# A change to a kernel

A Trainium2 kernel in raw Bass. Each change is traced through the code before it is run; then its result is given, and at the end why.

## The inputs

From the reference program:

~~~python
kernel_name = 'mk_early_fusion_d1_tok_img768_r4_62c36d'
~~~

The reference program's inputs, by name, type and shape:

~~~text
x: float32 [4, 32, 128, 128]
txt: float32 [4, 128, 192]
L0_tok_conv_w: float32 [128, 32, 8, 8]
L0_tok_conv_b: float32 [128]
L0_tok_ln1_g: float32 [2, 128]
L0_tok_ln1_b: float32 [2, 128]
L0_tok_qkv_w: float32 [2, 128, 1536]
L0_tok_out_w: float32 [2, 512, 128]
L0_tok_out_b: float32 [2, 128]
L0_tok_ln2_g: float32 [2, 128]
L0_tok_ln2_b: float32 [2, 128]
L0_tok_ff1_w: float32 [2, 128, 512]
L0_tok_ff1_b: float32 [2, 512]
L0_tok_ff2_w: float32 [2, 512, 128]
L0_tok_ff2_b: float32 [2, 128]
L0_tok_lnf_g: float32 [128]
L0_tok_lnf_b: float32 [128]
L0_tok_head_w: float32 [128, 192]
L0_tok_head_b: float32 [192]
L0_attn_g: float32 [512, 512]
L0_attn_attention_mask: float32 [1, 512]
L0_attn_Wq: float32 [192, 192]
L0_attn_bq: float32 [192]
L0_attn_Wv: float32 [192, 192]
L0_attn_bv: float32 [192]
L0_ffn_norm_scale: float32 [192]
L0_ffn_gate_w: float32 [16, 192]
L0_ffn_gate_b: float32 [16]
L0_ffn_mlp1_w: float32 [16, 768, 192]
L0_ffn_mlp1_b: float32 [16, 768]
L0_ffn_mlp2_w: float32 [16, 192, 384]
L0_ffn_mlp2_b: float32 [16, 192]
~~~

## The kernel

This version passes the check below. Parts that the changes do not touch are left out, as marked.

~~~python
import concourse.bass as bass
from concourse import mybir
from contextlib import ExitStack
import math
P = 128
NB, NPIX, D, KT = 4, 256, 128, 16
NT_IMG = NB * NPIX // P
LAYERS, INNER, HD, MLP = 2, 512, 64, 512
NPAIR = INNER // P
C, NH, DH = 192, 12, 16
NT = 12
KEYB = 12
QS = 1536
CB = C - P
QG = 4
QW = QS // QG
STK = 52
STKW = 64
ROW2 = 64
E, TOPK, FF = 16, 4, 384
BUCKET = QS + P
BIAS_BANK = (3, 4, 5, 0, 1, 2)
SPARE = E * BUCKET
MT = (TOPK * QS - E) // P + E
NSPARE = MT - TOPK * NT
# ... lines 26 to 29 left out
W1C = 2 * FF + FF
HROW = P // 2
DUMP = NT * P
LANE = [("conv", 0)]
for _l in range(LAYERS):
    LANE += [(_s, _l) for _s in ("T", "A", "Q", "B", "K", "W", "C", "T", "D1", "D2")]
LANE += [("T", LAYERS), ("H", 0), ("PT", 0), ("PP", 0)]
FIRST_LANE = LANE + [("S0", 0), ("S1", 0), ("S2", 0)]
TEXT_LANE = [("N", 0), ("PT", 0), ("PP", 0)]
# ... lines 39 to 46 stand in the diff
TOK_ACC = sum(ACC_JOBS.get(_s, 0) for _s, *_ in schedule())
def fusion_kernel(nc, patches, conv_w, cols, rows, qkv_w, out_w, ff1_w, ff2_w, head_w, txt,
                  wqv_a, wqv_b, gate_a, gate_b, nscale, w1_a, w1_b, w2, b2, out, xs):
    f32, f16, i32, u32 = mybir.dt.float32, mybir.dt.float16, mybir.dt.int32, mybir.dt.uint32
    ALU, ACT, AX = mybir.AluOpType, mybir.ActivationFunctionType, mybir.AxisListType
    ctx = ExitStack()
    with ctx:
        def sb(name, shape, dt=f32):
            return ctx.enter_context(nc.sbuf_tensor(name, shape, dt))
        def sem(name):
            return ctx.enter_context(nc.semaphore(name))
        ps = ctx.enter_context(nc.psum_tensor("ps", [P, 8 * 512], f32))
        def bank(i):
            return ps[:, i * 512:(i + 1) * 512]
        big = sb("big", [P, E * 2 * 768 + E * 3 * C])
        at = [0]
        def carve(n):
            at[0] += n
            return big[:, at[0] - n:at[0]]
        patch_sb = [carve(KT * NPIX).rearrange("p (k n) -> p k n", k=KT) for _ in range(NB)]
        convw_sb = carve(KT * D).rearrange("p (k d) -> p k d", k=KT)
        qkvw_sb = carve(LAYERS * 3 * INNER).rearrange("p (l n) -> p l n", l=LAYERS)
# ... lines 69 to 77 left out
        kT, qT = [[image_sb[b][:, i, :].rearrange("p (h n) -> p h n", h=NPAIR) for b in range(NB)] for i in (2, 3)]
        at[0] = 0
        v_perm = carve(NT * C).rearrange("p (t c) -> p t c", t=NT)
        w2_sb = carve(E * 3 * C)
# ... lines 82 to 87 stand in the diff
        t_row = carve(RW)
        mid = sb("mid", [P, 8448 + NH * STKW])
        probs = [mid[:, i * QS:(i + 1) * QS] for i in range(3)]
        ab = mid[:, 3 * QS:5 * QS].bitcast(f16)
# ... lines 92 to 101 stand in the diff
        ctx_w = mid[:, 4096:6144].rearrange("p (b k d) -> p b k d", b=NB, k=NPAIR)
        wqva_sb = mid[:, 6144:6528]
        wqvb_sb = mid[0:CB + 1, 6528:6912]
        hnT_both = mid[:, 6912:7424].rearrange("p (s n) -> p s n", s=2)
        hnT = [hnT_both[:, s, :] for s in range(2)]
        h_nrm = [mid[:, 7424 + 192 * i:7616 + 192 * i] for i in range(2)]
        rows_sb = mid[:, 7808:7808 + 5 * D]
# ... lines 109 to 125 left out
        v_dram = nc.dram_tensor("v_dram", (QS, C), f32, kind="Internal").ap()
        w1_cat = nc.dram_tensor("w1_cat", (E * P, W1C), f32, kind="Internal").ap()
        odd_sum = nc.dram_tensor("odd_sum", (DUMP + P, C), f32, kind="Internal").ap()
        sums = (out, odd_sum)
        h_res = sb("h_res", [P, NT, C])
# ... lines 131 to 137 stand in the diff
        zero_rows = sb("zero_rows", [P, RW])
        gatea_sb = sb("gatea_sb", [P, E])
        gateb_sb = sb("gateb_sb", [CB + 1, E])
# ... lines 141 to 184 left out
        slot_f = gd
        wexp = sb("wexp", [P, TOPK])
# ... lines 187 to 194 stand in the diff
        consts_ready = sem("consts_ready")
        pool_step = sem("pool_step")
        dve_step = sem("dve_step")
        acc_ready, acc_taken = sem("acc_ready"), sem("acc_taken")
# ... lines 199 to 202 left out
        trk_ready, trk_taken = sem("trk_ready"), sem("trk_taken")
        ctxw_ready, ctxw_taken = sem("ctxw_ready"), sem("ctxw_taken")
        mv_ready, rstd_ready = sem("mv_ready"), sem("rstd_ready")
        y_ready = sem("y_ready")
# ... lines 207 to 213 stand in the diff
        oacc_ready = sem("oacc_ready")
        onrm_ready, h_ready = sem("onrm_ready"), sem("h_ready")
# ... lines 216 to 219 left out
        base_ready = sem("base_ready")
        plan_cols_ready, plan_ready = sem("plan_cols_ready"), sem("plan_ready")
        spare_zero, buckets_zero = sem("spare_zero"), sem("buckets_zero")
        x_in, x_read = [sem(f"x_in{q}") for q in range(NW)], sem("x_read")
        b2_in, x_copied = sem("b2_in"), sem("x_copied")
        b1_in, b1_psum, b1_ready = sem("b1_in"), sem("b1_psum"), sem("b1_ready")
        w1_in, w1_joined = [sem(f"w1_in{q}") for q in range(NW)], sem("w1_joined")
        xT_ready = sem("xT_ready")
        h_done, glu_ready, lin_ready, sig_ready = sem("h_done"), sem("glu_ready"), sem("lin_ready"), sem("sig_ready")
        prod_ready, actv_ready = sem("prod_ready"), sem("actv_ready")
        y_psum, y_sb = sem("y_psum"), sem("y_sb")
        y_ready2, y_out = sem("y_ready2"), [sem("y_out0"), sem("y_out1")]
        zero_sums, sums_joined = sem("zero_sums"), sem("sums_joined")
        gd_ready, wexp_ready, token_ready = sem("gd_ready"), sem("wexp_ready"), sem("token_ready")
# ... lines 234 to 243 stand in the diff
                eng.wait_ge(consts_ready, NCONST)
            eng.wait_ge(s, value)
        class Chain:
            def __init__(self, eng, s):
                self.eng, self.sem, self.base, self.n = eng, s, 0, 0
            def __call__(self, ins, held=False):
                self.n += 1
                ins.then_inc(self.sem, 1)
# ... lines 252 to 258 stand in the diff
        def _(sp):
            for k in range(0, KT, KT // 4):
# ... lines 261 to 268 stand in the diff
                                (headb_sb, rows[:, 5 * D:5 * D + C].broadcast_to([P, C]), headb_in)):
                sp.dma_start(dst, src).then_inc(s, 16)
            for dst, src in ((wqva_sb, wqv_a), (wqvb_sb, wqv_b), (gatea_sb[:], gate_a), (gateb_sb[:], gate_b),
                             (nscale_sb[:], nscale.broadcast_to([P, C]))):
                sp.dma_start(dst, src).then_inc(small_in, 16)
            for b in range(NB):
                sp.dma_start(h_res[:, 3 * b + 2, :], txt[b]).then_inc(small_in, 16)
            sp.wait_ge(pool_step, 1)
            sp.dma_start(xs[SPARE:SPARE + NSPARE * P, :].rearrange("(t p) c -> p t c", p=P),
                         zero_rows[:].unsqueeze(1).broadcast_to([P, NSPARE, RW])).then_inc(spare_zero, 16)
            sp.dma_start(odd_sum.rearrange("(t p) c -> p t c", p=P),
                         zero_rows[:, 0:C].unsqueeze(1).broadcast_to([P, NT + 1, C])).then_inc(zero_sums, 16)
            sp.wait_ge(spare_zero, 16)
# ... lines 282 to 291 stand in the diff
                        sp.dma_start(v_rows[:, t, :], qv[:, t, C:2 * C]).then_inc(v_out, 16)
                        sent += 1
                    if b is not None:
                        sp.wait_ge(v_out, 16 * sent)
                        ps_ = slice(b * (P // NB), (b + 1) * (P // NB))
# ... lines 297 to 313 stand in the diff
                    sp.wait_ge(h_done, j * 2 - (2 * NW - 2))
                row = sp.value_load(exrow_i[0:1, bass.ds(j, 1)], min_val=0, max_val=(E - 1) * P)
                sp.dma_start(w1_tile[q], w1_cat[bass.ds(row, P), :]).then_inc(w1_in[q], 16)
            def load_rows(j, q):
                if not isinstance(j, int) or j >= NW:
                    sp.wait_ge(x_read, j - (NW - 1))
                    sp.wait_ge(x_copied, j - (NW - 1))
                row = sp.value_load(row_i[0:1, bass.ds(j, 1)], min_val=0, max_val=SPARE + (NSPARE - 1) * P)
                sp.dma_start(xt[q], xs[bass.ds(row, P), :]).then_inc(x_in[q], 16)
            load_weights(0, 0)
            sp.wait_ge(rows_out, 16 * (TOPK * NT + 1))
# ... lines 325 to 334 left out
                load_weights(j, j % NW)
        @block.gpsimd
# ... lines 337 to 349 stand in the diff
            nc.gpsimd.memset(zero_rows[:], 0.0).then_inc(consts_ready, 1)
            nc.gpsimd.memset(phalf[:], 0.5).then_inc(consts_ready, 1)
            nc.gpsimd.memset(nhalf[:], -0.5).then_inc(consts_ready, 1)
            nc.gpsimd.memset(mid[:, 2048:4096], 0.0).then_inc(consts_ready, 1)
            nc.gpsimd.memset(seen[:], 0.0).then_inc(consts_ready, 1)
            nc.gpsimd.memset(euler[:], math.e).then_inc(consts_ready, 1)
            for dst, pat, per_partition in ((iota_e, [[1, E]], 0), (bucket0, [[BUCKET, E]], 0), (token_no, [[P, NT]], 1)):
                nc.gpsimd.iota(dst[:], pattern=pat, base=0, channel_multiplier=per_partition,
                               allow_small_or_imprecise_dtypes=True).then_inc(consts_ready, 1)
            for i, dst in enumerate((hnT[0], hnT[1], tT)):
                pool.wait_ge(consts_ready, NCONST - 3 + i)
                nc.gpsimd.memset(dst[CB:CB + 1, P:2 * P], 1.0).then_inc(consts_ready, 1)
            pool.wait_ge(consts_ready, NCONST)
# ... lines 363 to 365 left out
            pool.wait_ge(rows_in, 16)
            def ln_rstd(i, n):
                pool.wait_ge(mv_ready, i + 1)
                step(nc.gpsimd.tensor_scalar(vps[:, 0:n], mv[:, 0:n, 1], 1e-5, None, ALU.add))
                nc.gpsimd.tensor_tensor(rstd[:, 0:n], vps[:, 0:n], nhalf[:, 0:n], ALU.pow).then_inc(rstd_ready, 1)
            def norm_root(n):
                pool.wait_ge(ss_ready, n + 1)
                nc.gpsimd.tensor_tensor(nrm[:], ss[:], phalf[:, 0:NH], ALU.pow).then_inc(nrm_ready, 1)
# ... lines 374 to 382 stand in the diff
                    norm_root(1)
                if stage == "T" and l < LAYERS:
                    pool.wait_ge(y_ready, t_norm[b])
                    off = D * (1 + l) if before_attention[b] else D * (3 + l)
                    before_attention[b] = not before_attention[b]
                    x = x_res[:, 2 * b:2 * b + 2, :]
                    nc.gpsimd.tensor_tensor(x, x, rows_sb[:, off:off + D].unsqueeze(1).broadcast_to([P, 2, D]),
                                            ALU.add).then_inc(xbias_ready, 1)
# ... lines 391 to 401 left out
            pool.wait_ge(acc_taken, TOK_ACC)
# ... lines 403 to 405 left out
            def head_v(n, r):
                nc.gpsimd.tensor_copy(vhead[r][:, :, 0:DH], v_perm[:, :, bass.ds(n * DH, DH)]).then_inc(vhead_ready, 1)
            def route(r, par):
                pool.wait_ge(onrm_ready, r + 1)
                hr = h_res[:, bass.ds(r, 1), :].rearrange("p a c -> p (a c)")
                nc.gpsimd.tensor_tensor(hr, hr, o_nrm[:], ALU.add).then_inc(h_ready, 1)
            def route2(r, par):
# ... lines 413 to 419 left out
                nc.gpsimd.tensor_tensor(hr, hr, ln[:], ALU.add).then_inc(base_ready, 1)
# ... lines 421 to 441 left out
            pool.wait_ge(v_in, 16 * NB)
# ... lines 443 to 450 left out
                    assert step.n == POOL_STEPS, step.n
# ... lines 452 to 458 stand in the diff
            route(NT - 1, 1)
# ... lines 460 to 469 left out
            def add_rows(j, q, before):
# ... lines 471 to 474 left out
                nc.gpsimd.indirect_dma_start(
                    sums[r], bass.IndirectOffsetOnAxis(ap=tok_idx[q], axis=0), yt[q], None,
                    compute_op=ALU.add).then_inc(y_out[r], 16)
# ... lines 478 to 498 left out
            pool.dma_start(out[0:DUMP, :].rearrange("(a b) c -> a (b c)", b=6),
                           odd_sum[0:DUMP, :].rearrange("(a b) c -> a (b c)", b=6),
                           max_dma_last_dim=4608, accum_op=ALU.add).then_inc(sums_joined, 16)
            pool.wait_ge(sums_joined, 16)
        @block.tensor
        def _(pe):
            acc, acts, kts = [0], [0], [0]
            def acc_job():
                if acc[0] >= 2:
                    pe.wait_ge(acc_taken, acc[0] - 1)
                acc[0] += 1
                return bank((acc[0] - 1) % 2)
            def act_job():
                if acts[0] >= 2:
                    pe.wait_ge(act_taken, acts[0] - 1)
# ... lines 514 to 546 stand in the diff
                        for k in range(KT):
                            last = nc.tensor.matmul(o, patch_sb[b][:, k, s * P:s * P + P], convw_sb[:, k, :],
                                                    start=(k == 0), stop=(k == KT - 1))
# ... lines 550 to 557 left out
                if stage == "A":
                    if b == 0 and l == 0:
                        pe.wait_ge(qkvw_in, 16)
# ... lines 561 to 657 left out
                if stage == "PT":
                    pe.wait_ge(y_ready, norm_of[tiles])
# ... lines 660 to 665 left out
                if stage == "PP":
                    pe.wait_ge(small_in, 16 * 9)
                    pe.wait_ge(act_taken, pt_of[tiles])
                    for s in range(2):
# ... lines 670 to 680 stand in the diff
            SETS = [ps[:, 0:QS], ps[:, QS:2 * QS]]
            oacc = bank(6)
            def scores(n_par, kb, s):
# ... lines 684 to 690 left out
                last.then_inc(scores_ready, 1)
            def weighted(n, par, kb):
                if kb == 0:
                    pe.wait_ge(vhead_ready, n + 1)
                    pe.wait_ge(oacc_ready, n)
                pe.wait_ge(probs_ready, n * KEYB + (kb + 1))
                for g in range(QG):
                    last = nc.tensor.matmul(oacc[32 * g:32 * g + 32, 0:QW], vhead[par][:, kb, :],
                                            probs[kb % 3][:, g * QW:(g + 1) * QW], start=(kb == 0),
# ... lines 700 to 706 stand in the diff
                last.then_inc(tr_ready, 1)
            def t_transpose(r, par, job):
                pe.wait_ge(tr_taken, job)
                pe.wait_ge(t_ready, r + 1)
                nc.tensor.transpose(b7[:, 0:P], t_row[:, 0:P], ident[:])
                nc.tensor.transpose(b7[0:CB, P:2 * P], t_row[:, P:C], ident[:]).then_inc(tr_ready, 1)
            def logits(job):
                pe.wait_ge(tr_taken, job)
                nc.tensor.matmul(b7[:, 0:E], tT[:, 0:P], gatea_sb[:], start=True, stop=False)
                nc.tensor.matmul(b7[:, 0:E], tT[0:CB + 1, P:2 * P], gateb_sb[:], start=False, stop=True).then_inc(tr_ready, 1)
            def ranks(r, job):
                pe.wait_ge(tr_taken, job)
                pe.wait_ge(mask_ready, r + 1)
                nc.tensor.matmul(b7[:, 0:E], tri[:], mask[:], start=True, stop=False)
                nc.tensor.matmul(b7[:, 0:E], ones16[:], seen[:], start=False, stop=True).then_inc(tr_ready, 1)
            def counts(job):
                pe.wait_ge(tr_taken, job)
# ... lines 724 to 760 stand in the diff
                for p in (0, 1):
                    pe_head(i * 2 + (1 + p), i * 2 + p, 1 - p, False, False)
# ... lines 763 to 786 left out
            nc.tensor.transpose(ps[0:E, (NT - 1) * P:NT * P], comb_all[:, NT - 1, :], ident[:]).then_inc(combT_psum, 1)
# ... lines 788 to 790 left out
            pe.wait_ge(tr_taken, base + 5)
            pe.wait_ge(plan_cols_ready, 1)
# ... lines 793 to 799 stand in the diff
            def x_transpose(j, q, n_loaded):
                pe.wait_ge(x_in[q], n_loaded)
                o = bank(7 * (q % 2))
                nc.tensor.transpose(o[:, 0:P], xt[q][:, 0:P], ident[:])
                nc.tensor.transpose(o[:, P:2 * P], xt[q][:, P:2 * P], ident[:]).then_inc(x_read, 1)
            def mlp1(j, q, n_loaded, narrow_first=False):
# ... lines 806 to 811 left out
                def wide(begins, ends):
# ... lines 813 to 819 left out
                def narrow(begins, ends):
# ... lines 821 to 866 left out
        def _(act):
# ... lines 868 to 873 left out
            kts, trks, acc, half = 0, 0, 0, {}
            for stage, l, b, tiles in schedule():
                if stage == "T":
# ... lines 877 to 879 left out
                    src = act_job()
                    nc.scalar.activation(yT[:, b * NPIX:(b + 1) * NPIX], src[:, 0:NPIX], ACT.Identity,
                                         bias=cols_sb[:, o:o + 1], scale=cols_sb[:, g:g + 1]).then_inc(act_taken, 1)
                if stage == "A":
# ... lines 884 to 891 left out
                    for t in (2 * b, 2 * b + 1):
                        src = act_job()
# ... lines 894 to 902 left out
                if stage == "D1":
                    for hp in range(2):
                        src = act_job()
# ... lines 906 to 910 left out
                if stage == "PT":
                    src = act_job().rearrange("p (s n) -> p s n", s=2)
# ... lines 913 to 980 left out
        def _(dve):
# ... lines 982 to 1002 left out
            b7 = bank(7)
            b7h = bank(7).bitcast(f16)
# ... lines 1005 to 1008 left out
            def pairs(ap):
                return ap.rearrange("p (j i) c -> p i j c", i=2)
            def halves(ap):
                return ap.rearrange("p (i j) c -> p i j c", i=2)
            def prep_squares(n):
                qh = qv[:, bass.ds(n, 1), 0:C].rearrange("p a c -> p (a c)")
                step(nc.vector.tensor_tensor(sq[:], qh, qh, ALU.mult))
                nc.vector.reduce_sum(ss[:], heads(sq[:]), AX.X).then_inc(ss_ready, 1)
            def prep(n):
                qh = qv[:, bass.ds(n, 1), 0:C].rearrange("p a c -> p (a c)")
                dve.wait_ge(nrm_ready, n + 1)
# ... lines 1020 to 1025 stand in the diff
                step(nc.vector.reduce_sum(aa[:], heads(sq[:]), AX.X))
                nc.vector.tensor_copy(key_tok[:, :, 16:32], key_tok[:, :, 0:16])
                step(nc.vector.tensor_copy(key_tok[:, :, 48:49], aa[:].unsqueeze(2)))
                nc.vector.tensor_copy(pairs(qry_tok[:, :, 0:16]), halves(key_tok[:, :, 0:16]))
# ... lines 1030 to 1048 stand in the diff
            for stage, l, b, tiles in schedule():
                mine = (2 * b, 2 * b + 1) if b is not None else ()
                if stage == "conv":
                    for t in mine:
                        src = acc_job()
                        nc.vector.tensor_tensor(x_res[:, t, :], src[:, 0:D], rows_sb[:, 0:D], ALU.add).then_inc(acc_taken, 1)
                    dve.wait_ge(acc_taken, acc[0])
# ... lines 1056 to 1059 left out
                if stage == "A":
# ... lines 1061 to 1067 left out
                    for t in mine:
                        src = acc_job().rearrange("p (h d) -> p h d", h=8)
                        step(nc.vector.reduce_max(qmax[:, t, :], src, AX.X))
                        nc.vector.tensor_tensor(q_tok[t].rearrange("p (h d) -> p h d", h=8), src,
                                                qmax[:, t, :].unsqueeze(2).broadcast_to([P, 8, HD]),
                                                ALU.subtract).then_inc(acc_taken, 1)
# ... lines 1074 to 1085 left out
                if stage == "K":
                    src = acc_job().rearrange("p (h n) -> p h n", h=NPAIR)
# ... lines 1088 to 1092 left out
                if stage == "W":
                    ctxws += 1
                    dve.wait_ge(ctxw_ready, ctxws)
                    nc.vector.tensor_tensor(ctx_w[:, b, :, :], bank(7).rearrange("p (h n) -> p h n", h=NPAIR),
                                            krec8[:, :, b:b + 1].broadcast_to([P, NPAIR, D]),
                                            ALU.mult).then_inc(ctxw_taken, 1)
                if stage in ("C", "D2"):
                    dve.wait_ge(xbias_ready, bias_of[b])
                    for t in mine:
                        src = acc_job()
                        nc.vector.tensor_tensor(x_res[:, t, :], src[:, 0:D], x_res[:, t, :], ALU.add).then_inc(acc_taken, 1)
                    dve.wait_ge(acc_taken, acc[0])
                    image_norm(b)
                if stage == "H":
                    dve.wait_ge(headb_in, 16)
                    for t in tiles:
                        src = acc_job()
                        nc.vector.tensor_tensor(h_res[:, t, :], src[:, 0:C], headb_sb, ALU.add).then_inc(acc_taken, 1)
                    dve.wait_ge(acc_taken, acc[0])
# ... lines 1112 to 1120 left out
                if stage == "PP":
                    for t in tiles:
                        src = acc_job()
                        nc.vector.tensor_copy(qv[:, t, :], src[:, 0:2 * C]).then_inc(acc_taken, 1)
                if stage == "S0":
# ... lines 1126 to 1137 stand in the diff
            dve.wait_ge(b1_psum, 1)
            b1_cols3 = b1_cols.rearrange("p (e h c) -> p e h c", h=2, c=3)
            b1_src = b7[:, 0:E * 6].rearrange("p (e h c) -> p e h c", h=2, c=3)
            nc.vector.tensor_copy(b1_cols3[:, :, 0, :], b1_src[:, :, 0, :])
            nc.vector.tensor_scalar(b1_cols3[:, :, 1, :], b1_src[:, :, 1, :], 1.0, None, ALU.add).then_inc(b1_ready, 1)
            def output(r, job):
                dve.wait_ge(tr_ready, job + 1)
                src = b7[:, 0:QW].rearrange("p (c g d) -> p c g d", c=3, g=QG)
                step(nc.vector.reciprocal(o_rec[:].unsqueeze(3), src[:, :, :, 16:17]))
                dst = o_nrm[:].rearrange("p (g c d) -> p c g d", g=QG, c=3)
                nc.vector.tensor_tensor(dst, src[:, :, :, 0:DH], o_rec[:].unsqueeze(3).broadcast_to([P, 3, QG, DH]),
                                        ALU.mult).then_inc(onrm_ready, 1)
                nc.vector.tensor_copy(bank_mark[:], ones[:, 0:1]).then_inc(tr_taken, 1)
            def norm_stats(r, par):
                hr = h_res[:, bass.ds(r, 1), :].rearrange("p a c -> p (a c)")
                dve.wait_ge(h_ready, r + 1)
                step(nc.vector.bn_stats(stat[:, 0, :], hr))
                nc.vector.memset(bank_mark[:], 0.0)
                nc.vector.bn_aggr(mv[:, 0, :], stat[:, 0, :]).then_inc(lmv_ready, 1)
            def norm_square(r, par):
                hr = h_res[:, bass.ds(r, 1), :].rearrange("p a c -> p (a c)")
                dve.wait_ge(lrstd_ready, r + 1)
                dve.wait_ge(lmv_ready, r + 1)
                step(nc.vector.tensor_scalar(ln[:], hr, mv[:, 0, 0:1], rstd[:, 0:1], ALU.subtract, ALU.mult))
                step(nc.vector.tensor_tensor(sq[:], ln[:], ln[:], ALU.mult))
                nc.vector.reduce_sum(ms[:], sq[:], AX.X).then_inc(ms_ready, 1)
            def norm_rows(r, par):
                dve.wait_ge(rms_ready, r + 1)
                dve.wait_ge(rows_out, r * (16 * TOPK) + 16)
                nc.vector.scalar_tensor_tensor(t_row[:, 0:C], ln[:], rms[:], nscale_sb[:], ALU.mult,
                                               ALU.mult).then_inc(t_ready, 1)
                nc.vector.scalar_tensor_tensor(t_row[:, C:C + CB], ln[:, P:C], rms[:], nscale_sb[:, P:C], ALU.mult, ALU.mult)
                nc.vector.tensor_copy(t_row[:, TOKEN:RW].bitcast(u32), token_no[:, bass.ds(r, 1)])
            def tT_copy(job):
                dve.wait_ge(tr_ready, job + 1)
                nc.vector.tensor_copy(tT[:, 0:P], b7[:, 0:P])
                nc.vector.tensor_copy(tT[0:CB, P:2 * P], b7[0:CB, P:2 * P]).then_inc(tr_taken, 1)
            def choose(r, job):
                dve.wait_ge(tr_ready, job + 1)
                nc.vector.tensor_copy(logit[:], b7[:, 0:E]).then_inc(tr_taken, 1)
                held_wait(dve, tr_taken, job + 1)
                step(nc.vector.max(top8[:], logit[:]))
                nc.vector.tensor_scalar(gd[:], top8[:, 0:TOPK], top8[:, 0:1], None, ALU.subtract).then_inc(gd_ready, 1)
                step(nc.vector.max_index(top_i[:], top8[:], logit[:]))
                step(nc.vector.tensor_copy(top_f[:], top_i[:, 0:TOPK]))
                step(nc.vector.tensor_tensor(onehot[:], iota_e[:].unsqueeze(1).broadcast_to([P, TOPK, E]),
                                             top_f[:].unsqueeze(2).broadcast_to([P, TOPK, E]), ALU.is_equal))
                with nc.allow_low_precision(reason="a sum of zeros and ones"):
                    nc.vector.reduce_sum(mask[:], onehot[:].rearrange("p k e -> p e k"), AX.X).then_inc(mask_ready, 1)
            def place(r, par, job):
                dve.wait_ge(tr_ready, job + 1)
                nc.vector.tensor_tensor(slot_e[:], b7[:, 0:E], bucket0[:], ALU.add).then_inc(tr_taken, 1)
                dve.wait_ge(tr_taken, job + 1)
                step(nc.vector.tensor_tensor(slot_oh[:], onehot[:], slot_e[:].unsqueeze(1).broadcast_to([P, TOPK, E]), ALU.mult))
                step(nc.vector.tensor_tensor(seen[:], seen[:], mask[:], ALU.add))
                step(nc.vector.reduce_sum(slot_f[:], slot_oh[:], AX.X))
                nc.vector.tensor_copy(slot_u[:], slot_f[:]).then_inc(slots_ready, 1)
            def weigh(r):
                comb = comb_all[:, bass.ds(r, 1), :].rearrange("p a e -> p (a e)")
                dve.wait_ge(wexp_ready, r + 1)
                nc.vector.tensor_tensor(slot_oh[:], onehot[:], wexp[:].unsqueeze(2).broadcast_to([P, TOPK, E]), ALU.mult)
                step(nc.vector.reduce_sum(wsum[:], wexp[:], AX.X))
                nc.vector.reduce_sum(slot_e[:], slot_oh[:].rearrange("p k e -> p e k"), AX.X)
                step(nc.vector.reciprocal(wrec[:], wsum[:]))
# ... lines 1202 to 1236 stand in the diff
            before = step.n
            with dve.Fori(0, 4) as i:
                for p in (0, 1):
                    step.rebase(i * (2 * DVE_STEPS) + (before + DVE_STEPS * p))
# ... lines 1241 to 1256 left out
            dve.wait_ge(tr_ready, base + 5)
            nc.vector.tensor_copy(cnt, b7[:, 0:E]).then_inc(tr_taken, 1)
            dve.wait_ge(tr_taken, base + 5)
# ... lines 1260 to 1352 left out
~~~

## The check

Each version is built for the chip and then run in the instruction-level simulator with its race detector on. The run must end, and the outputs must be finite and agree with the reference within bounds. A version can fail by a data race, a semaphore race, a deadlock, NaN or inf, wrong values, a read of memory that it has not written, or a refusal by the build. The simulator fills memory that was never written with NaN and refuses most reads of bytes that still belong to an earlier tile.

## Change 1, to the kernel above

~~~diff
--- before.py
+++ after.py
@@ -39,8 +39,10 @@
 def schedule():
     lanes = [(len(LANE) - 5 + i, TEXT_LANE, None, (6 * i + 2, 6 * i + 5)) for i in range(2)]
     lanes += [(b, LANE if b else FIRST_LANE, b, (3 * b, 3 * b + 1)) for b in range(NB)]
-    return [(*lane[slot - start], b, tiles) for slot in range(len(LANE) + NB - 1)
-            for start, lane, b, tiles in lanes if 0 <= slot - start < len(lane)]
+    order = [(*lane[slot - start], b, tiles) for slot in range(len(LANE) + NB - 1)
+             for start, lane, b, tiles in lanes if 0 <= slot - start < len(lane)]
+    order[1:3] = [order[2], order[1]]
+    return order
 NORMS = ("conv", "C", "D2", "H", "N")
 ACC_JOBS = {"conv": 2, "A": 2, "K": 1, "C": 2, "D2": 2, "H": 2, "PP": 2}
 ACT_JOBS = {"T": 1, "A": 2, "D1": 2, "PT": 1}
@@ -82,6 +84,8 @@
         w1_tile = [carve(W1C) for _ in range(NW)]
         w1_t = [t[:, 0:768] for t in w1_tile]
         w1_h = [t[:, 768:W1C] for t in w1_tile]
+        at[0] = NB * KT * NPIX
+        stk = carve(NH * STKW + 8 * STKW).bitcast(f16)
         xt = [carve(RW) for _ in range(NW)]
         b1_rows = carve(P)[0:E * 6]
         b1_cols = carve(E * 6)
@@ -92,10 +96,12 @@
         keysT, qrysT = [[ab[:, (2 * i + k) * QS:(2 * i + k + 1) * QS] for i in range(2)] for k in range(2)]
         vhead = [mid[:, 5 * QS + i * KEYB * 32:5 * QS + (i + 1) * KEYB * 32]
                  .rearrange("p (k d) -> p k d", k=KEYB) for i in range(2)]
-        stk = mid[:, 5 * QS + 2 * KEYB * 32:5 * QS + 2 * KEYB * 32 + NH * STKW].bitcast(f16)
-        key_tok = stk[:, 0:NH * STKW].rearrange("p (h c) -> p h c", h=NH)
-        qry_tok = stk[:, NH * STKW:2 * NH * STKW].rearrange("p (h c) -> p h c", h=NH)
-        stack_pair = [t.rearrange("p (j i) c -> p j (i c)", i=2) for t in (key_tok, qry_tok)]
+        key_flat, qry_flat = stk[:, 0:NH * P], stk[:, NH * P:(NH + 8) * P]
+        key_both = key_flat.rearrange("p (h i c) -> p h i c", h=NH, i=2)
+        key_tok = key_both[:, :, 0, :]
+        qry_tok = qry_flat[:, 0:6 * P].rearrange("p (h c) -> p h c", h=NH)
+        qry_more = qry_flat[:, 6 * P:8 * P].rearrange("p (j c) -> p j c", j=2)
+        qry_late = qry_flat[:, 0:2 * P].rearrange("p (j c) -> p j c", j=2)[:, :, STKW:STKW + STK]
         x_res = mid[:, 0:1024].rearrange("p (t d) -> p t d", t=NT_IMG)
         x_nrm = mid[:, 1024:2048].rearrange("p (t d) -> p t d", t=NT_IMG)
         ctx_bd = mid[:, 2048:4096].rearrange("p (b k d) -> p b k d", b=NB, k=NPAIR)
@@ -131,7 +137,6 @@
         qv = sb("qv", [P, NT, 2 * C])
         cols_sb = sb("cols_sb", [P, 18])
         ident = sb("ident", [P, P])
-        ident16 = sb("ident16", [P, P], f16)
         ones = sb("ones", [P, P])
         tri = sb("tri", [P, P], f16)
         ones16 = sb("ones16", [P, P], f16)
@@ -187,8 +192,8 @@
         wsum = sb("wsum", [P, 1])
         wrec = sb("wrec", [P, 1])
         top8 = sb("top8", [P, 8])
-        convw_in, patch0_in = [[sem(f"{name}{q}") for q in range(4)] for name in ("convw_in", "patch0_in")]
-        patch_in = [None] + [sem(f"patch_in{b}") for b in range(1, NB)]
+        convw_in, patch0_in, patch1_in = [[sem(f"{name}{q}") for q in range(4)] for name in ("convw_in", "patch0_in", "patch1_in")]
+        patch_in = [None, None] + [sem(f"patch_in{b}") for b in range(2, NB)]
         rows_in, tokw_in = sem("rows_in"), sem("tokw_in")
         small_in, cols_in, qkvw_in, headb_in = sem("small_in"), sem("cols_in"), sem("qkvw_in"), sem("headb_in")
         xbias_ready = sem("xbias_ready")
@@ -207,7 +212,7 @@
         qexp_ready, qrec_ready, qnorm_ready = sem("qexp_ready"), sem("qrec_ready"), sem("qnorm_ready")
         w_in = sem("w_in")
         scores_ready, probs_ready, probs_used = sem("scores_ready"), sem("probs_ready"), sem("probs_used")
-        stack_ready, tr_ready, tr_taken = sem("stack_ready"), sem("tr_ready"), sem("tr_taken")
+        stack_ready, stack_in, tr_ready, tr_taken = sem("stack_ready"), sem("stack_in"), sem("tr_ready"), sem("tr_taken")
         vhead_ready = sem("vhead_ready")
         v_out, v_in = sem("v_out"), sem("v_in")
         ss_ready, nrm_ready = sem("ss_ready"), sem("nrm_ready")
@@ -234,10 +239,9 @@
         combT_psum, combT_ready = sem("combT_psum"), sem("combT_ready")
         bias_psum, bias_added = sem("bias_psum"), sem("bias_added")
         out_init, plan_consts = sem("out_init"), sem("plan_consts")
-        NCONST = 19
-        TR7 = 6
+        NCONST = 17
         def tr_base(r):
-            return r * TR7 + 4
+            return r * 4
         def held_wait(eng, s, value):
             if not isinstance(value, int):
                 value = eng.snap(value)
@@ -252,7 +256,7 @@
                 (held_wait if held else type(self.eng).wait_ge)(self.eng, self.sem, self.base + self.n)
             def rebase(self, base):
                 self.base, self.n = base, 0
-        DVE_STEPS = 22
+        DVE_STEPS = 23
         POOL_STEPS = 2
         block = ctx.enter_context(nc.Block())
         @block.sync
@@ -261,8 +265,11 @@
                 ks = slice(k, k + KT // 4)
                 sp.dma_start(convw_sb[:, ks, :], conv_w[:, ks, :]).then_inc(convw_in[k * 4 // KT], 16)
                 sp.dma_start(patch_sb[0][:, ks, :], patches[0][:, ks, :]).then_inc(patch0_in[k * 4 // KT], 16)
-            for dst, src, s in ((rows_sb, rows[:, 0:5 * D].broadcast_to([P, 5 * D]), rows_in), (cols_sb[:], cols, cols_in),
-                                (patch_sb[1], patches[1], patch_in[1]), (qkvw_sb, qkv_w, qkvw_in),
+            sp.dma_start(rows_sb, rows[:, 0:5 * D].broadcast_to([P, 5 * D])).then_inc(rows_in, 16)
+            for k in range(0, KT, KT // 4):
+                ks = slice(k, k + KT // 4)
+                sp.dma_start(patch_sb[1][:, ks, :], patches[1][:, ks, :]).then_inc(patch1_in[k * 4 // KT], 16)
+            for dst, src, s in ((cols_sb[:], cols, cols_in), (qkvw_sb, qkv_w, qkvw_in),
                                 (patch_sb[2], patches[2], patch_in[2]), (outw_sb, out_w, tokw_in),
                                 (patch_sb[3], patches[3], patch_in[3]), (ff1w_sb, ff1_w, tokw_in),
                                 (ff2w_sb, ff2_w, tokw_in), (headw_sb, head_w, tokw_in),
@@ -282,10 +289,22 @@
             for e in range(E):
                 sp.dma_start(xs[e * BUCKET:(e + 1) * BUCKET, :].rearrange("(a b) c -> a (b c)", a=P),
                              xs[SPARE:SPARE + BUCKET, :].rearrange("(a b) c -> a (b c)", a=P)).then_inc(buckets_zero, 16)
+            def stacks(n, par):
+                sp.wait_ge(stack_ready, n + 1)
+                if n >= 2:
+                    sp.wait_ge(scores_ready, (n - 1) * KEYB)
+                sp.dma_start_transpose(out=keysT[par].rearrange("c (h n) -> c h n", n=P), in_=key_flat).then_inc(stack_in, 16)
+                sp.dma_start_transpose(out=qrysT[par][:, 0:8 * P].rearrange("c (j n) -> c j n", n=P),
+                                       in_=qry_flat).then_inc(stack_in, 16)
             v_rows = v_dram.rearrange("(t p) c -> p t c", p=P)
             jobs = sent = 0
             for stage, _, b, tiles in schedule():
                 jobs += ACC_JOBS.get(stage, 0)
+                if stage == "C":
+                    weights_read = jobs
+                if stage == "S2":
+                    sp.wait_ge(acc_taken, weights_read)
+                    stacks(0, 0)
                 if stage == "PP":
                     sp.wait_ge(acc_taken, jobs)
                     for t in tiles:
@@ -297,17 +316,22 @@
                         sp.dma_start(v_perm[ps_], v_dram.rearrange("(t h) c -> t h c", h=NH)[ps_]).then_inc(v_in, 16)
             sp.wait_ge(v_in, 16 * NB)
             sp.dma_start(b1_rows, w1_b[CB:CB + 1, :].rearrange("o (k c) -> (o k) c", c=P)).then_inc(b1_in, 16)
-            cat = w1_cat.rearrange("(e p) c -> p e c", p=P)
-            sp.wait_ge(vhead_ready, 1)
-            sp.dma_start(w2_sb, w2).then_inc(w_in, 16)
-            sp.dma_start(cat[:, :, 0:768], w1_a.rearrange("p (e c) -> p e c", e=E)).then_inc(w1_joined, 16)
-            for half in range(2):
-                sp.dma_start(cat[HROW * half:HROW * half + CB, :, 768:W1C],
-                             w1_b[0:CB, :].rearrange("p (e c) -> p e c", e=E)[:, :, half * FF:(half + 1) * FF]
-                             ).then_inc(w1_joined, 16)
-            sp.wait_ge(tr_taken, tr_base(NT - 2))
             sp.dma_start(b2_sb, b2).then_inc(b2_in, 16)
-            sp.wait_ge(w1_joined, 16 * 3)
+            cat, wide = [t.rearrange(f"{a} c -> p e c", **k) for t, a, k in
+                         ((w1_cat, "(e p)", dict(p=P)), (w1_a.rearrange("p (e c) -> e p c", e=E), "e p", {}))]
+            narrow = w1_b[0:CB, :].rearrange("p (e c) -> p e c", e=E)
+            pieces = [(w2_sb[:, k * (E // 2) * 3 * C:(k + 1) * (E // 2) * 3 * C],
+                       w2[:, k * (E // 2) * 3 * C:(k + 1) * (E // 2) * 3 * C], w_in) for k in range(2)]
+            pieces += [(cat[:, e:e + 4, 0:768], wide[:, e:e + 4, :], w1_joined) for e in range(0, E, 4)]
+            pieces += [(cat[HROW * half:HROW * half + CB, :, 768:W1C], narrow[:, :, half * FF:(half + 1) * FF], w1_joined)
+                       for half in range(2)]
+            sp.wait_ge(acc_taken, TOK_ACC)
+            for n in range(1, NT):
+                stacks(n, n % 2)
+                if 2 <= n < 2 + len(pieces):
+                    dst, src, s = pieces[n - 2]
+                    sp.dma_start(dst, src).then_inc(s, 16)
+            sp.wait_ge(w1_joined, 16 * 6)
             sp.wait_ge(plan_ready, 1)
             def load_weights(j, q):
                 if not isinstance(j, int) or j >= NW:
@@ -337,13 +361,10 @@
         def _(pool):
             step = Chain(pool, pool_step)
             nc.gpsimd.memset(ident[:], 0.0).then_inc(consts_ready, 1)
-            nc.gpsimd.memset(ident16[:], 0.0).then_inc(consts_ready, 1)
             nc.gpsimd.memset(ones[:], 1.0).then_inc(consts_ready, 1)
             nc.gpsimd.memset(ones16[:], 1.0).then_inc(consts_ready, 1)
-            pool.wait_ge(consts_ready, 4)
+            pool.wait_ge(consts_ready, 3)
             nc.gpsimd.affine_select(out=ident[:], in_=ident[:], compare_op=ALU.not_equal, fill=1.0, base=0,
-                                    pattern=[[-1, P]], channel_multiplier=1).then_inc(consts_ready, 1)
-            nc.gpsimd.affine_select(out=ident16[:], in_=ident16[:], compare_op=ALU.not_equal, fill=1.0, base=0,
                                     pattern=[[-1, P]], channel_multiplier=1).then_inc(consts_ready, 1)
             nc.gpsimd.affine_select(out=tri[:], in_=ones16[:], compare_op=ALU.is_gt, fill=0.0, base=0,
                                     pattern=[[1, P]], channel_multiplier=-1).then_inc(consts_ready, 1)
@@ -374,9 +395,10 @@
             norms, qs = 0, 0
             for stage, l, b, _ in schedule():
                 if stage == "S0":
-                    nc.gpsimd.memset(key_tok[:, :, 50:52], -0.5).then_inc(consts_ready, 1)
-                    for part in (key_tok, qry_tok):
-                        nc.gpsimd.memset(part[:, :, STK:STKW], 0.0).then_inc(consts_ready, 1)
+                    nc.gpsimd.memset(key_both[:, :, :, 50:52], -0.5).then_inc(consts_ready, 1)
+                    nc.gpsimd.memset(key_both[:, :, :, STK:STKW], 0.0).then_inc(consts_ready, 1)
+                    nc.gpsimd.memset(qry_tok[:, :, STK:STKW], 0.0).then_inc(consts_ready, 1)
+                    nc.gpsimd.memset(qry_more[:, :, STK:P], 0.0).then_inc(consts_ready, 1)
                     nc.gpsimd.memset(qry_tok[:, :, 48:50], -0.5).then_inc(consts_ready, 1)
                     norm_root(0)
                 if stage == "S1":
@@ -452,7 +474,6 @@
             step.rebase(before + 8 * POOL_STEPS)
             pool_head(NT - 3, NT - 4, 1, False, False)
             pool_head(NT - 2, NT - 3, 0, False, False, prep2=False)
-            pool.wait_ge(tr_taken, tr_base(NT - 2))
             nc.gpsimd.iota(edges, pattern=[[P, NT]], base=0, channel_multiplier=0,
                            allow_small_or_imprecise_dtypes=True).then_inc(plan_consts, 1)
             pool_head(NT - 1, NT - 2, 1, False, True)
@@ -514,33 +535,24 @@
                 acts[0] += 1
                 return bank(2 + (acts[0] - 1) % 2)
             b7 = bank(7)
-            b7h = bank(7).bitcast(f16)
-            def stacks(g, n, job):
-                if not isinstance(job, int) or job:
-                    pe.wait_ge(tr_taken, job)
-                if g == 0:
-                    pe.wait_ge(stack_ready, n + 1)
-                for s in range(6):
-                    last = nc.tensor.transpose(b7h[:, s * P:(s + 1) * P], stack_pair[g][:, s, :], ident16[:])
-                last.then_inc(tr_ready, 1)
             pe.wait_ge(consts_ready, NCONST)
             trks, trqs, ctxws = 0, 0, 0
             norms, qs = 0, 0
             norm_of, t_job, kt_of, v_job, trk_of, trq_of, ctx_job, ctxw_of, hid_job, pt_of = ({} for _ in range(10))
             for stage, l, b, tiles in schedule():
                 mine = (2 * b, 2 * b + 1) if b is not None else ()
-                if stage == "conv" and b == 0:
+                if stage == "conv" and b < 2:
                     tile = [acc_job()[:, 0:D] for s in range(2)]
                     for k in range(KT):
                         if k * 4 % KT == 0:
                             pe.wait_ge(convw_in[k * 4 // KT], 16)
-                            pe.wait_ge(patch0_in[k * 4 // KT], 16)
+                            pe.wait_ge((patch0_in, patch1_in)[b][k * 4 // KT], 16)
                         for s in range(2):
                             last = nc.tensor.matmul(tile[s], patch_sb[b][:, k, s * P:s * P + P], convw_sb[:, k, :],
                                                     start=(k == 0), stop=(k == KT - 1))
                             if k == KT - 1:
                                 last.then_inc(acc_ready, 1)
-                if stage == "conv" and b:
+                if stage == "conv" and b >= 2:
                     pe.wait_ge(patch_in[b], 16)
                     for s in range(2):
                         o = acc_job()[:, 0:D]
@@ -670,11 +682,6 @@
                         o = acc_job()[:, 0:2 * C]
                         nc.tensor.matmul(o, hnT[s][:, 0:P], wqva_sb, start=True, stop=False)
                         nc.tensor.matmul(o, hnT[s][0:CB + 1, P:2 * P], wqvb_sb, start=False, stop=True).then_inc(acc_ready, 1)
-                if stage == "S2":
-                    pe.wait_ge(trk_taken, trks)
-                    pe.wait_ge(ctxw_taken, ctxws)
-                    for g in range(2):
-                        stacks(g, 0, g)
                 if stage in NORMS:
                     norms += 1
                     norm_of[b] = norm_of[tiles] = norms
@@ -700,7 +707,10 @@
                                             stop=(kb == KEYB - 1), tile_position=(0, 32 * g))
                 last.then_inc(probs_used, 1)
             def out_transpose(r, job):
-                pe.wait_ge(tr_taken, job)
+                if isinstance(r, int) and r == 0:
+                    pe.wait_ge(b1_ready, 1)
+                else:
+                    pe.wait_ge(tr_taken, job)
                 pe.wait_ge(oacc_ready, r + 1)
                 for c in range(3):
                     last = nc.tensor.transpose(b7[:, c * P:(c + 1) * P], o_acc[:, c * P:(c + 1) * P], ident[:])
@@ -724,37 +734,27 @@
                 pe.wait_ge(slots_ready, NT)
                 nc.tensor.matmul(b7[:, 0:E], ones16[:], seen[:], start=True, stop=True).then_inc(tr_ready, 1)
             def pe_head(n, r, par, first, last):
-                base = 2 if first else tr_base(r)
+                base = None if first else tr_base(r)
                 for kb in range(KEYB):
                     if kb + 2 < KEYB:
                         scores(par, kb + 2, n * KEYB + (kb + 1))
                     elif not last:
                         if kb + 2 == KEYB:
-                            pe.wait_ge(tr_taken, base + (2 if first else 3))
+                            pe.wait_ge(stack_in, n * 32 + 64)
                         scores(1 - par, kb + 2 - KEYB, n * KEYB + (kb + 1))
                     weighted(n, par, kb)
-                    if first:
-                        if kb == 5:
-                            pe.wait_ge(b1_ready, 1)
-                            stacks(0, n + 1, base)
-                        if kb == 8: stacks(1, n + 1, base + 1)
-                    elif not last:
+                    if not first:
                         if kb == 1: out_transpose(r, base)
-                        if kb == 2: stacks(0, n + 1, base + 1)
-                        if kb == 5: stacks(1, n + 1, base + 2)
-                        if kb == 7: t_transpose(r, 1 - par, base + 3)
-                        if kb == 8: logits(base + 4)
-                        if kb == 10: ranks(r, base + 5)
-                    else:
-                        if kb == 1: out_transpose(r, base)
-                        if kb == 7: t_transpose(r, 1 - par, base + 1)
-                        if kb == 8: logits(base + 2)
-                        if kb == 10: ranks(r, base + 3)
+                        if kb == 6: t_transpose(r, 1 - par, base + 1)
+                        if kb == 7: logits(base + 2)
+                        if kb == 9: ranks(r, base + 3)
             pe.wait_ge(acc_taken, TOK_ACC)
-            pe.wait_ge(tr_taken, 2)
+            pe.wait_ge(stack_in, 32)
             scores(0, 0, None)
             scores(0, 1, None)
             pe.wait_ge(b1_in, 16)
+            pe.wait_ge(trk_taken, trks)
+            pe.wait_ge(ctxw_taken, ctxws)
             nc.tensor.transpose(b7[:, 0:E * 6], b1_rows, ident[0:E * 6, 0:E * 6]).then_inc(b1_psum, 1)
             pe_head(0, None, 0, True, False)
             with pe.Fori(0, 4) as i:
@@ -793,7 +793,7 @@
             for c in range(2):
                 last = nc.tensor.matmul(b7[0:1, c * P:(c + 1) * P], plan_cols[:, c:c + 1], ident[:], start=True, stop=True)
             last.then_inc(tr_ready, 1)
-            pe.wait_ge(w_in, 16)
+            pe.wait_ge(w_in, 16 * 2)
             pe.wait_ge(plan_ready, 1)
             pe.wait_ge(tr_taken, base + 6)
             pe.wait_ge(bias_added, NT // 2)
@@ -1020,6 +1020,8 @@
                 step(nc.vector.tensor_scalar(nrmc[:], nrm[:], 1e-12, None, ALU.max))
                 step(nc.vector.reciprocal(rn[:], nrmc[:]))
                 step(nc.vector.tensor_tensor(heads(qn[:]), heads(qh), per_head(rn[:]), ALU.mult))
+                if not isinstance(n, int) or n:
+                    dve.wait_ge(stack_in, n * 32)
                 nc.vector.tensor_copy(key_tok[:, :, 0:16], heads(qn[:]))
                 step(nc.vector.tensor_tensor(sq[:], qn[:], qn[:], ALU.mult))
                 nc.vector.tensor_tensor(key_tok[:, :, 32:48], heads(qn[:]), key_tok[:, :, 0:16], ALU.subtract)
@@ -1030,19 +1032,9 @@
                 nc.vector.tensor_copy(pairs(qry_tok[:, :, 32:48]), halves(key_tok[:, :, 0:16]))
                 nc.vector.tensor_copy(pairs(qry_tok[:, :, 16:32]), halves(key_tok[:, :, 32:48]))
                 step(nc.vector.tensor_tensor(key_tok[:, :, 49:50], aa[:].unsqueeze(2), key_tok[:, :, 48:49], ALU.subtract))
-                nc.vector.tensor_copy(pairs(qry_tok[:, :, 50:52]), halves(key_tok[:, :, 48:50])).then_inc(stack_ready, 1)
-            def stack_copy(g, par, job):
-                dve.wait_ge(tr_ready, job + 1)
-                if g < 2:
-                    src = b7h[ROW2 * g:ROW2 * g + STK, 0:6 * P].rearrange("p (j n) -> p j n", j=6)
-                    for row in (0, ROW2):
-                        dst = keysT[par][row:row + STK, :].rearrange("p (j i n) -> p i j n", j=6, i=2)[:, g]
-                        last = nc.vector.tensor_copy(dst, src)
-                else:
-                    nc.vector.tensor_copy(qrysT[par][:, 0:6 * P], b7h[:, 0:6 * P])
-                    last = nc.vector.tensor_copy(qrysT[par][0:STK, 6 * P:8 * P], b7h[ROW2:ROW2 + STK, 0:2 * P])
-                if g:
-                    last.then_inc(tr_taken, 1)
+                nc.vector.tensor_copy(key_both[:, :, 1, 0:50], key_tok[:, :, 0:50])
+                step(nc.vector.tensor_copy(pairs(qry_tok[:, :, 50:52]), halves(key_tok[:, :, 48:50])))
+                nc.vector.tensor_copy(qry_more[:, :, 0:STK], qry_late).then_inc(stack_ready, 1)
             dve.wait_ge(rows_in, 16)
             kts, qs, trqs, ctxws, biases, acts, pt_job = 0, 0, 0, 0, 0, 0, 0
             kt_of, bias_of = {}, {}
@@ -1126,12 +1118,9 @@
                     dve.wait_ge(acc_taken, acc[0])
                     prep_squares(0)
                 if stage == "S1":
-                    dve.wait_ge(consts_ready, NCONST + 4)
+                    dve.wait_ge(consts_ready, NCONST + 5)
                     prep(0)
                     prep_squares(1)
-                if stage == "S2":
-                    for g in range(3):
-                        stack_copy(g, 0, (0, 0, 1)[g])
             prep(1)
             assert acc[0] == TOK_ACC, acc[0]
             dve.wait_ge(acc_taken, acc[0])
@@ -1202,35 +1191,19 @@
                 nc.vector.tensor_scalar(t_row[:, COMB:TOKEN], slot_e[:], wrec[:], None, ALU.mult)
                 step(nc.vector.tensor_scalar(comb, slot_e[:], wrec[:], None, ALU.mult))
             def dve_head(n, r, par, first, last, prep2=True):
-                base = 2 if first else tr_base(r)
+                base = None if first else tr_base(r)
                 if not first:
                     output(r, base)
-                if first:
-                    for g in range(3):
-                        stack_copy(g, 1 - par, base + (0, 0, 1)[g])
-                elif not last:
-                    stack_copy(0, 1 - par, base + 1)
-                    norm_stats(r, 1 - par)
-                    stack_copy(1, 1 - par, base + 1)
-                    norm_square(r, 1 - par)
-                    stack_copy(2, 1 - par, base + 2)
-                    norm_rows(r, 1 - par)
-                    if prep2:
-                        prep_squares(n + 2)
-                    tT_copy(base + 3)
-                    choose(r, base + 4)
-                    weigh(r)
-                    place(r, 1 - par, base + 5)
-                else:
                     norm_stats(r, 1 - par)
                     norm_square(r, 1 - par)
                     norm_rows(r, 1 - par)
+                if not last and prep2:
+                    prep_squares(n + 2)
+                if not first:
                     tT_copy(base + 1)
                     choose(r, base + 2)
                     weigh(r)
                     place(r, 1 - par, base + 3)
-                if first:
-                    prep_squares(n + 2)
                 if not last and prep2:
                     prep(n + 2)
             dve_head(0, None, 0, True, False)
~~~

### Trace

**Step 1. The diff, in order.**
- `schedule()`: entries 1 and 2 are swapped, so conv of image 1 precedes T of image 0.
- `stk` moves from `mid` to `big`, column 16384, 1280 fp32 columns. `xt`, `b1_rows`, `b1_cols` and `t_row` follow it.
- The key and query views become 128-wide blocks. `ident16` is dropped.
- Semaphores: `patch1_in` ×4 and `stack_in`. `NCONST` 19→17, `tr_base(r)` = 4r, `DVE_STEPS` 22→23.
- SP: patch 1 is split, `stacks()` issues DMA transposes, and the w1/w2 loads are cut into 8 pieces.
- Pool: five S0 memsets; the `tr_taken` wait before `edges` is removed.
- PE: bank 7 stack transposes are removed, conv 1 is split, and `out_transpose`, the head's job numbers and the `b1_ready` wait change.
- DVE: `stack_copy` is removed; `prep` gets a `stack_in` wait and two copies; `dve_head` is reordered.

**Step 2. Schedule and conv 1.** Entry 0 is image 0 conv; slot 1 gave T(0), then conv(1). All engines walk the same list, so the swap is consistent. Conv 1 takes acc jobs 2 and 3, waiting for `acc_taken` 1 and 2, which conv 0 supplies. `patch1_in[q]` receives one DMA each and is waited for at 16. Nothing circular appears.

**Step 3. Does the new `stk` overwrite live data?** Columns 16384 to 17664 lie in `convw_sb` (16384 to 18432). The last conv is image 3, slot 3. The Pool memsets come at S0, slot 25, after Pool has waited for `y_ready` of later norms, which follow PE's conv. The left-out carves are not visible; on the printed lines the space is free.

**Step 4. View sizes.** `stk` holds 2560 f16: keys 12·128 = 1536, queries 8·128 = 1024. `qry_tok` takes 768 and `qry_more` 256. Key columns 0:50 are copied to the second half, and 50:52 and 52:64 are memset in both. `qry_late` takes columns 64:116 of blocks 0 and 1, heads 6 and 7, which is what the old copy from row `ROW2` supplied. Columns 52:128 of `qry_more` are zero. Every byte transposed is written.

**Step 5. Constants.** The start loses the `ident16` memset and select, 19−2 = 17, and the wait of 4 becomes 3. S0 has five increments and DVE waits for `NCONST + 5`. `prep` gains one `step`, matching 23.

**Step 6. Transpose legality and streams.** Data are 2-byte, 128 partitions, destination SBUF, issued from SP. The Trainium skill's DMA page requires transposes on HWDGE and warns about different streams in flight together; only SP transposes here. Block h of `key_flat` becomes `keysT[c, h, n]`, the old layout with both row halves filled.

**Step 7. Can `stack_in` be met by the wrong DMA?** Each `stacks(n)` adds 32. PE in head n waits for 32n+64, the total through `stacks(n+1)`. `stacks(n+2)` needs `stack_ready` n+3, so `prep(n+2)`, which first waits for 32(n+2). No later transpose can contribute early. First: 32 before `scores(0, 0)`. Middle: head 5 waits for 224. Last used: head 10 waits for 384 = 12·32.

**Step 8. Destination reuse.** `stacks(n)` for n ≥ 2 waits for `scores_ready` (n−1)·12, exactly the scores of heads 0 to n−2. `stacks(0, 0)` writes `mid` 4608:6144, over `ctx_w`. It waits for `acc_taken` through the last C (slot 20), whose matmuls read it. `keysT[1]` covers `wqva_sb` from 6144, and SP waits for `TOK_ACC` before `stacks(1, 1)`.

**Step 9. Deadlock question.** DVE `prep(n+2)` needs `stacks(n+1)`, which needs `prep(n+1)` and scores of head n−1. PE needs `stacks(n+1)` at kb 10. Each points backwards. `w1_joined` gets 4+2 = 6 pieces and `w_in` 2, both waited for in full. The pieces run at n = 2 to 9.

**Step 10. Bank 7 job numbers.** Head r uses jobs 4r to 4r+3: output, tT, choose, place. DVE uses the same bases. The tail from 44 with a count job gives 49 = base+5. The moved `trk_taken` and `ctxw_taken` waits still precede the b1 transpose into bank 7. The first scores precede them, but `TOK_ACC` covers the K and C consumers of that data.

**Step 11. What replaces the removed `b1_ready` wait?** The b1 transpose writes `b7[:, 0:E * 6]`, and DVE reads it as `b1_src`, then increments `b1_ready`. The old PE waited for that in head 0 at kb 5. The new wait is under `if isinstance(r, int) and r == 0`. Head 0 is called with `first` True and makes no `out_transpose`. The call for r = 0 comes from `pe_head(i * 2 + (1 + p), i * 2 + p, ...)` inside `pe.Fori(0, 4)`, where r is an expression of the register. It is not an `int`, so the branch is never taken. The other arm waits for `tr_taken` ≥ 4·0 = 0 in the first trip, which is true at once.

**Step 12. Does another wait close it?** Before that transpose PE has waited for `stack_in` 64. That reaches `prep(1)`, which stands before the b1 copies on DVE. `stack_in` 96, which would follow DVE's head 0, is waited for only at kb 10 of head 1, while the transpose is at kb 1. `oacc_ready` 1 and `probs_ready` depend on left-out ScalarE lines. `vhead_ready` 2 comes from Pool. It would close the pair only if `head_v(1)` follows `norm_root(2)`, since `ss_ready` 3 lies after the copies. That order is left out. No printed wait orders DVE's bank 7 reads before PE's columns 0:384 write. DVE normally finishes early, so values would likely stay right, but the accesses are unordered in one bank, which the Trainium skill's PSUM page says must be guarded by semaphore.

**Step 13. Remaining places.** `b2_sb` and `edges` lose waits on the old stack reads in `mid`; the stack has left `mid`, though their addresses are left out. `prep_squares` still follows `norm_rows`.

**Step 14. Weighing.** Layout, counts and transposes agree. The one fault visible is the dead `b1_ready` branch, leaving PE's first `out_transpose` unordered with DVE's `b1_src` reads. Unless a hidden Pool order covers it, a data race on bank 7 is the expected first failure; the forecast carries that uncertainty.

Verdict before the run: it fails with a data race (chance of passing: 43 in 100).

### Result

The version failed with a data race.

~~~text
PsumBankConflict: PSUM bank conflict (core 0): PE WRITE(ps) and the earlier DVE READ(ps) both use PSUM bank 7, partitions 0-31, and nothing orders them: the earlier instruction is DVE instruction #390 and engine PE is only synchronized with DVE instructions through #388.
Prior Instruction I-5516 : DVE TensorScalarPtr out=[dt.float32@big_set+18887:[[33792, 128], [6, 16], [1, 3]]] in=[dt.float32@ps_set+3587:[[4096, 128], [6, 16], [1, 3]], 1] op0=AluOpType.add reverse0=False op1=AluOpType.bypass reverse1=False apply_transpose=False is_tensor_scalar_addr=False is_scalar_tensor_tensor=False is_tensor_tensor_scan=False negate_second_output=False  update:S[b1_ready]++1
Current Instruction I-2394 :  PE Matmult wait:S[oacc_ready]>=R[PE_tmp_2360] out=[dt.float32@ps_set+3584:[[4096, 128], [1, 128]]] in=[dt.float32@ident_set:[[128, 128], [1, 128]], dt.float32@o_acc_set:[[384, 128], [1, 128]]] start_tensor_calc=True stop_tensor_calc=True is_transpose=True tile_size=(128, 128) tile_position=(0, 0) 
  F
~~~

## Trying a fix

Steps 11 and 12 found this fault: DVE #390, the TensorScalarPtr that increments `b1_ready`, reads bank 7, while PE's `out_transpose` is synchronized only through #388. A repair needs a live `b1_ready` wait between the b1 transpose and the loop, once, where no register test decides it.

~~~diff
--- before.py
+++ after.py
@@ -708,8 +708,5 @@
                 last.then_inc(probs_used, 1)
             def out_transpose(r, job):
-                if isinstance(r, int) and r == 0:
-                    pe.wait_ge(b1_ready, 1)
-                else:
-                    pe.wait_ge(tr_taken, job)
+                pe.wait_ge(tr_taken, job)
                 pe.wait_ge(oacc_ready, r + 1)
                 for c in range(3):
@@ -758,4 +755,5 @@
             nc.tensor.transpose(b7[:, 0:E * 6], b1_rows, ident[0:E * 6, 0:E * 6]).then_inc(b1_psum, 1)
             pe_head(0, None, 0, True, False)
+            pe.wait_ge(b1_ready, 1)
             with pe.Fori(0, 4) as i:
                 for p in (0, 1):
~~~

The wait now runs on PE before the loop, so every later bank 7 write follows DVE's second b1 read. It cannot close a circle: PE issues the b1 transpose before head 0, and DVE's copies need only that and `prep(1)`, whose `stack_in` 32 PE has already seen. No count or space changes. The remaining risk is a fault hidden behind this one, likely in the tail or at the left-out addresses of `b2_sb` and `edges`. Chance of passing: 76 in 100.

The patched version passed the check.

The run confirms the unconditional `b1_ready` wait (not run on a chip); it cures the fault. The `out_transpose` hunk, untested alone, only drops a dead branch. PE can no longer start the loop, the `scores` issued there included, before DVE's read ends. The forecast's "between the b1 transpose and the loop" is too narrow: an unconditional `b1_ready` wait inside `out_transpose`, ahead of its transposes, would order the pair too. So would a wait in head 0 at kb 5, where the old code had it. The forecast's "need only that and `prep(1)`" omits `dve.wait_ge(acc_taken, acc[0])`, a count PE also awaited. Its tail and address risks guessed at left-out lines.

## Why change 1 failed

The deciding rule is that accesses by two engines to one PSUM bank and quadrant must be ordered by semaphore waits, directly or through other engines; it is in the message and in the Trainium skill's PSUM page. Before the change, head 0's unconditional wait at kb 5 supplied it. By that page, overlapping accesses on a chip raise `PSUM_COLLISION` and can return wrong data. Whether they would coincide here was not run.

The trace in hindsight. The forecast was right, and by the real cause. Step 11 decided it. Step 12 correctly held `stack_in` 64 to reach only `prep(1)`, and 96 to come too late at kb 10 of head 1. Its open doubt, a left-out Pool or ScalarE order through `vhead_ready`, `oacc_ready` or `probs_ready`, is settled: the message finds none covering DVE's last read.

Step 8 is false in one extent: "`stacks(0, 0)` writes `mid` 4608:6144". The transposes write 1536 and 1024 f16, hence 4608:5888; the conclusion stands.

Step 12's "values would likely stay right" was a guess. Step 3's free space and step 13's addresses rested on left-out lines. The patched version passed, so the run showed no second fault behind the first.

To carry over. When a wait is moved under a Python test on a loop index, check every call inside a `Fori`: in `pe.Fori(0, 4)` here the index is an expression, so `isinstance(r, int)` is false even in the trip where it equals 0. Then evaluate the other arm's wait for that trip, and see whether it or any other wait still orders the accesses that the moved wait ordered.
